# A change to a kernel

A Trainium2 kernel in raw Bass for eight cores. Each change is traced through the code before it is run; then its result is given, and at the end why.

## The inputs

From the reference program:

~~~python
kernel_name = 'mk_seq_preln_d1_jaxref_1024_3f6bd9'
def setup_inputs(seed: int = 0):
    np.random.seed(seed)
    _w = jnp.asarray
    def _L0_attn_setup():
        import jax, jax.numpy as jnp
        import numpy as np
        import math
        DK = 1024
        key = jax.random.key(seed)
        k1, k2 = jax.random.split(key)
        x = jax.random.normal(k1, (4, 2048, 1024), dtype=jnp.float32)
        W = jax.random.normal(k2, (1024, 3 * DK), dtype=jnp.float32) * (1.0 / math.sqrt(1024))
        b = jnp.zeros((3 * DK,), dtype=jnp.float32)
        return {'x': x, 'W': W, 'b': b}
    _L0_attn_in = _L0_attn_setup()
    def _L0_ffn_setup():
        import jax, jax.numpy as jnp
        import numpy as np
        D = 1024
        F = 1024
        E = 8
        K = 2
        B, T = (2, 2048)
        def _moe_forward(x, router_w, w1, w2, shared_gate_up, shared_down, shared_gate_w):
            b, t, d = x.shape
            xf = x.reshape(-1, d)
            n = xf.shape[0]
            logits = xf @ router_w
            probs = jax.nn.softmax(logits, axis=-1)
            topw, topi = jax.lax.top_k(probs, K)
            combine = jnp.zeros((n, E), dtype=probs.dtype).at[jnp.arange(n)[:, None], topi].add(topw)
            h = jax.nn.silu(jnp.einsum('nd,edf->nef', xf, w1))
            ye = jnp.einsum('nef,efd->ned', h, w2)
            routed = jnp.einsum('ne,ned->nd', combine, ye)
            gu = xf @ shared_gate_up
            gate, up = (gu[:, :F], gu[:, F:])
            shared = jax.nn.silu(gate) * up @ shared_down
            shared = jax.nn.sigmoid(xf @ shared_gate_w) * shared
            return (routed + shared).reshape(b, t, d)
        key = jax.random.key(seed)
        ks = jax.random.split(key, 7)
        std = 0.02
        x = jax.random.normal(ks[0], (B, T, D), dtype=jnp.float32)
        router_w = jax.random.normal(ks[1], (D, E), dtype=jnp.float32) * std
        w1 = jax.random.normal(ks[2], (E, D, F), dtype=jnp.float32) * std
        w2 = jax.random.normal(ks[3], (E, F, D), dtype=jnp.float32) * std
        shared_gate_up = jax.random.normal(ks[4], (D, 2 * F), dtype=jnp.float32) * std
        shared_down = jax.random.normal(ks[5], (F, D), dtype=jnp.float32) * std
        shared_gate_w = jax.random.normal(ks[6], (D, 1), dtype=jnp.float32) * std
        return {'x': x, 'router_w': router_w, 'w1': w1, 'w2': w2, 'shared_gate_up': shared_gate_up, 'shared_down': shared_down, 'shared_gate_w': shared_gate_w}
    _L0_ffn_in = _L0_ffn_setup()
    _d = {
        "L0_attn_x": _L0_attn_in["x"],
        "L0_attn_W": _L0_attn_in["W"],
        "L0_attn_b": _L0_attn_in["b"],
        "L0_ffn_router_w": _L0_ffn_in["router_w"],
        "L0_ffn_w1": _L0_ffn_in["w1"],
        "L0_ffn_w2": _L0_ffn_in["w2"],
        "L0_ffn_shared_gate_up": _L0_ffn_in["shared_gate_up"],
        "L0_ffn_shared_down": _L0_ffn_in["shared_down"],
        "L0_ffn_shared_gate_w": _L0_ffn_in["shared_gate_w"],
    }
    _x0 = _d["L0_attn_x"]
    _d["L0_attn_x"] = jax.random.normal(jax.random.fold_in(jax.random.key(seed), 1), (2, 8192, 1024), dtype=_x0.dtype)
    del _x0
    return _d
~~~

## The kernel

This version passes the check below. Parts that the changes do not touch are left out, as marked.

~~~python
import numpy as np
import concourse.bass as bass
import concourse.mybir as mybir
from concourse.bass_utils import run_bass_kernel_spmd
F32 = mybir.dt.float32
BF16 = mybir.dt.bfloat16
U32 = mybir.dt.uint32
AF = mybir.ActivationFunctionType
ALU = mybir.AluOpType
AX = mybir.AxisListType
D = 1024
NT = 16
NKB = 8
SEQ = 8192
NEG_BIG = -9.0e15
EPS = 1e-5
NP = 4
NS = 39
TX_AT = 11
NXG = 6
NYB = 4
SPILL = 6
CAST_AT = 3
STREAMS = 3
PLACES = 2048
TILE_OF = [(s % STREAMS) * (NS // STREAMS) + s // STREAMS for s in range(NS)]
UNITS = [(kb, t) for kb in range(NKB) for t in range(2 * kb, NT)]
NU = len(UNITS)
FIRST = {kb: UNITS.index((kb, 2 * kb)) for kb in range(NKB)}
LAST = {kb: UNITS.index((kb, NT - 1)) for kb in range(NKB)}
PROJECT_AT = {1: 1, 3: 2, 4: 3, 5: 4, 7: 5, 8: 6, 9: 7}
FILLERS = {73: [(0, 0)], 74: [(0, 1), (0, 2)], 75: [(1, 0)], 76: [(1, 1)], 77: [(1, 2)], 78: [(2, 0), (2, 1)], 79: [(2, 2)]}
def halves(x):
    kb, t = UNITS[x]
    return 1 if t == 2 * kb else 2
class Once:
    def __init__(self, e):
        self.e = e
        self.seen = {}
    def wait_ge(self, sem, value):
        if value > self.seen.get(id(sem), 0):
            self.seen[id(sem)] = value
            self.e.wait_ge(sem, value)
class Job:
    def __init__(self, name, row, key, xn, xt):
        self.name, self.row, self.key, self.xn, self.xt = name, row, key, xn, xt
        self.next = None
        self.load_no = self.stats_no = self.norm_no = self.turn_no = None
def build_program():
    nc = bass.Bass("TRN2", target_bir_lowering=False, dynamic_dma_scratch_size=8192)
    def dram(name, shape, dty=F32, kind="ExternalInput"):
        return nc.dram_tensor(name, shape, dty, kind=kind).ap()
    xkv = dram("xkv", [SEQ, D])
    wqt = dram("wqt", [8, 128, 1024])
    wkt = dram("wkt", [8, 128, 1024])
    wvh = dram("wvh", [128, 8192])
    bqk = dram("bqk", [128, 16])
    bvh = dram("bvh", [1, D])
    maskh = dram("maskh", [128, 512], BF16)
    rwgh = dram("rwgh", [128, 72])
    consth = dram("consth", [128, 145])
    identh = dram("identh", [128, 256], BF16)
    w1p = dram("w1p", [8, 128, 8192])
    w2p = dram("w2p", [8, 128, 8192])
    wguh = dram("wguh", [8, 128, 2048])
    dwh = dram("dwh", [128, 8192])
    out = dram("out", [NT * 128 + 128, D], kind="ExternalOutput")
    wb1 = dram("wb1", [1024, 8192], BF16, kind="Internal")
    wb2 = dram("wb2", [1024, 8192], BF16, kind="Internal")
    xs_rows = dram("xs_rows", [8 * PLACES, 516], U32, kind="Internal")
    base = (nc.sbuf_base + 63) // 64 * 64
    def at(name, cols, dty, off):
        return nc.alloc_sbuf_tensor_at(name, [128, cols], dty, offset=base + off)
    O = [at(f"O{t}", 1024, F32, 4096 * t) for t in range(NT)]
    QT = at("QT", 8 * 2048, BF16, 65536)
    XT = [at("XT0", 8192, BF16, 98304), at("XT1", 8192, BF16, 131072)]
    XN = [at("XN0", 8192, BF16, 114688), at("XN1", 8192, BF16, 147456)]
    M = at("M", 8192, BF16, 163840)
    WV = at("WV", 8192, BF16, 163840)
    xr = at("xr", 1024, F32, 188416)
    P = [at(f"P{i}", 1024, BF16, 192512 + 2048 * i) for i in range(NP)]
    PT = [at(f"PT{i}", 1024, BF16, 200704 + 2048 * i) for i in range(3)]
# ... lines 83 to 94 left out
    def small(name, cols, dty=F32):
        nbytes = (cols * (2 if dty == BF16 else 4) + 31) // 32 * 32
        t = at(name, cols, dty, small_at[0])
        small_at[0] += nbytes
        return t
    WQF = [at(f"WQF{i}", 1024, F32, 65536 + 4096 * i) for i in range(8)]
    WKF = [at(f"WKF{i}", 1024, F32, 131072 + 4096 * i) for i in range(8)]
    WQT = at("WQT", 8192, BF16, 0)
    WKT = at("WKT", 8192, BF16, 16384)
    bvs = at("bvs", 512, F32, 204800)
    HB = at("HB", 8 * 2048, BF16, 98304)
    W1 = [at("W10", 8192, BF16, 131072), at("W11", 8192, BF16, 65536), at("W12", 8192, BF16, 163840)]
    W2 = [at("W20", 8192, BF16, 147456), at("W21", 8192, BF16, 81920), at("W22", 8192, BF16, 180224)]
    DW = at("DW", 8192, BF16, 180224)
    XG = [at(f"XG{i}", 516, U32, (196608 if i < 3 else 98304 + 24576 - 3 * 2080) + 2080 * i) for i in range(NXG)]
    XTG = [at(f"XTG{i}", 1024, BF16, 202848 + 2048 * i) for i in range(2)]
    HS = [at(f"HS{i}", 1024, BF16, 98304 + 2048 * i) for i in range(2)]
    HT = [at(f"HT{i}", 1024, BF16, 102400 + 2048 * i) for i in range(2)]
    YB = [at(f"YB{i}", 1024, F32, 106496 + 4096 * i) for i in range(NYB)]
    big = [at(f"big{i}", NS * 8, F32, 196608 + 1248 * i) for i in range(2)]
    gu_at = [98304 + 20480, 98304 + 24576, 98304 + 28672, 163840, 167936, 172032, 176128, 147456]
    WGU = [at(f"WGU{i}", 2048, BF16, gu_at[i]) for i in range(8)]
    SG = [at(f"SG{i}", 512, BF16, 204800 + 1024 * i) for i in range(2)]
# ... lines 118 to 126 left out
    st = [small(f"st{i}", 12) for i in range(4)]
    mvr = [small(f"mvr{i}", 6) for i in range(4)]
    mv = [v[:, 0:2] for v in mvr]
    rs = [v[:, 2:4] for v in mvr]
    nb = [v[:, 4:5] for v in mvr]
    shift = [v[:, 5:6] for v in mvr]
    s_q = small("s_q", NT)
    nm = small("nm", NT * 2)
    den = small("den", NT)
    lb = small("lb", 4)
    ebias = small("ebias", 4)
    corr = small("corr", 4)
    lsum = small("lsum", 4)
    invl = small("invl", 2)
    rwg = small("rwg", 72, BF16)
    const = small("const", 145)
    iota8, io16, lt8 = const[:, 0:8], const[:, 8:24], const[:, 24:88]
    tile_of, pcol, trash, tokid = const[:, 88:127], const[:, 127:128], const[:, 128:129], const[:, 129:145]
    ident2 = small("ident2", 256, BF16)
    ident, before_me = ident2[:, 0:128], ident2[:, 128:256]
    lg = [small(f"lg{i}", 9) for i in range(2)]
    m8 = [small(f"m8{i}", 8) for i in range(2)]
    ix8 = [small(f"ix8{i}", 8, U32) for i in range(2)]
    pe8 = [small(f"pe8{i}", 8) for i in range(2)]
    etc = [small(f"etc{i}", 8) for i in range(2)]
    ixf = [v[:, 0:2] for v in etc]
    e3 = [v[:, 2:5] for v in etc]
    rsm = [v[:, 5:8] for v in etc]
    oh = [small(f"oh{i}", 16) for i in range(2)]
    ohs = [small(f"ohs{i}", 8, BF16) for i in range(2)]
    pos = [small(f"pos{i}", 8) for i in range(2)]
    picked = [small(f"picked{i}", 16) for i in range(2)]
    rank = [small(f"rank{i}", 2) for i in range(2)]
    run = small("run", 8)
    places = small("places", NT * 2, U32)
    XF = [small(f"XF{i}", 516, U32) for i in range(3)]
    xf_rows = [v[:, 0:512].bitcast(BF16) for v in XF]
    n_tiles, tile0, tile1 = small("n_tiles", 8), small("tile0", 8), small("tile1", 8)
    es, valid = small("es", NS), small("valid", NS)
    of_tile, n_of, row_of, same = [at(name, NS, F32, 207872 + 160 * i) for i, name in
                                   enumerate(("of_tile", "n_of", "row_of", "same"))]
    xidx, widx, tix = small("xidx", NS, U32), small("widx", NS, U32), small("tix", NS, U32)
    coef = small("coef", NS)
    tmp2 = at("tmp2", NS * 2, F32, 208512)
    g_sb = small("g_sb", NT)
    assert base + small_at[0] <= nc.sbuf_usable_end, (base + small_at[0], nc.sbuf_usable_end)
    psum = lambda name: nc.alloc_psum_tensor(name, [128, 1024], F32)
    sp = [psum("sp0"), psum("sp1")]
    po = [psum("po0"), psum("po1")]
    bank = [sp[0][:, 0:512], sp[0][:, 512:1024], sp[1][:, 0:512], sp[1][:, 512:1024],
            po[0][:, 0:512], po[0][:, 512:1024], po[1][:, 0:512], po[1][:, 512:1024]]
    ring = bank[4:8]
    ring_bf = [v.bitcast(BF16) for v in ring]
    S = nc.alloc_semaphore
    def many(name, k):
        return [S(f"{name}{i}") for i in range(k)]
    d_bqk, d_mask, d_const, d_rw, d_bv = S("d_bqk"), S("d_mask"), S("d_const"), S("d_rw"), S("d_bv")
    d_w = many("d_wqk", 8)
    d_wk = many("d_wkh", 8)
    d_wl = many("d_wkl", 8)
    d_stage = {key: S("st_%s%d" % key) for key in stage}
    d_xr, d_wv, d_dw, d_out, d_spill, d_back = S("d_xr"), S("d_wv"), S("d_dw"), S("d_out"), S("d_spill"), S("d_back")
    d_gu = many("d_gu", 8)
    d_w1 = many("d_w1", STREAMS)
    d_w2 = many("d_w2", STREAMS)
    d_cast = S("d_cast")
    d_rows = many("d_rows", 3)
    d_xg = many("d_xg", NXG)
    d_sum = many("d_sum", NYB)
    s_m, s_uw = S("s_m"), S("s_uw")
    s_pj, s_sq, s_qk, s_av = S("s_pj"), S("s_sqm"), S("s_qk"), S("s_av")
    s_wv, s_lg, s_gu, s_dp = S("s_wv"), S("s_lg"), S("s_gu"), S("s_dp")
    s_rk, s_tx, s_g1, s_th, s_g2 = S("s_rk"), S("s_tx"), S("s_g1"), S("s_th"), S("s_g2")
    s_tn, s_pt, s_at, s_xf = S("s_tn"), S("s_pt"), S("s_at"), S("s_xf")
    v_const, v_sel, v_bv, v_bqk = S("v_const"), S("v_sel"), S("v_bv"), S("v_bqk")
    v_m, v_uw, v_st, v_mv, v_nb = S("v_m"), S("v_uw"), S("v_st"), S("v_mv"), S("v_nb")
    v_qt, v_sq, v_mk, v_mx, v_nm, v_o = S("v_qt"), S("v_sq"), S("v_mk"), S("v_mx"), S("v_nm"), S("v_o")
    v_iv, v_r, v_rt, v_hb, v_y = S("v_iv"), S("v_r"), S("v_rt"), S("v_hb"), S("v_y")
    v_w, a_w = S("v_w"), S("a_w")
    v_pt, v_xf = S("v_pt"), S("v_xf")
    v_tab, v_tx, v_th, v_rf, v_cf = S("v_tab"), S("v_tx"), S("v_th"), S("v_rf"), S("v_cf")
    a_tn, a_at, a_sh = S("a_tn"), S("a_at"), S("a_sh")
    a_m, a_qt, a_ln, a_rs, a_xn = S("a_m"), S("a_qt"), S("a_ln"), S("a_rs"), S("a_xn")
    a_eb, a_ex, a_co, a_dn = S("a_eb"), S("a_ex"), S("a_co"), S("a_dn")
# ... lines 211 to 251 left out
    def in_steps(jobs):
        out_ = []
        for i in range(len(jobs) + 2):
            if i < len(jobs):
                out_.append(("stats", jobs[i]))
            if 0 <= i - 1 < len(jobs):
                out_.append(("norm", jobs[i - 1]))
            if 0 <= i - 2 < len(jobs):
                out_.append(("turn", jobs[i - 2]))
        return out_
    START = in_steps([kv[0, j] for j in range(5)])
    TURN_FIRST = [kv[0, j] for j in (0, 4, 1, 2)]
    MORE = in_steps([kv[0, j] for j in range(5, 8)] + [own[2], own[3]])
    RETIRE = {}
# ... lines 266 to 273 left out
    NX = max(RETIRE) + 1
    for x in RETIRE:
        RETIRE[x].sort(key=lambda v: ("d", "c", "xf", "b", "at", "a").index(v[0]))
    NORMS = {x: [] for x in range(NX)}
# ... lines 278 to 298 left out
    def turns_of(steps):
        return [jb for what, jb in steps if what == "turn"]
    def turns_early(x):
        if x == 0:
            return turns_of(MORE)
        return turns_of(NORMS[x - 1]) if 0 < x and x - 1 not in LAST.values() else []
    def turns_late(x):
        return turns_of(NORMS[x]) if x in LAST.values() else []
    RT = 19
    TAB = 23
# ... lines 309 to 311 left out
    def count_steps(steps):
        for what, jb in steps:
            if what == "stats":
                jb.stats_no = counts["stats"]
                counts["stats"] += 1
            elif what == "norm":
                jb.norm_no = counts["norm"]
                counts["norm"] += 1
    def count_turn(jb):
        jb.turn_no = counts["turn"]
        counts["turn"] += 1
        ring_no["tn", jb.name] = len(ring_no)
    def count_project(p):
        for d2 in range(8):
            ring_no["pj", p, d2] = len(ring_no)
        ring_no["sq", p] = len(ring_no)
# ... lines 328 to 369 left out
    def normed(jb):
        return a_xn, jb.norm_no + 1
    def turned(jb):
        return a_tn, jb.turn_no + 1
    def spilled(n):
        return d_spill, 16 * n
    def stats_free(n):
        return a_xn, norm_of_stats[n - 4] + 1 if n >= 4 else 0
    def block_done(kb):
        return s_av, 2 * LAST[kb] + 2
    def projected(p):
        return s_sq, p + 1
    def pt_done(x):
        return v_pt, x + 1
    def at_done(t):
        return a_at, t + 1
    def xf_done(t):
        return v_xf, t + 1
    def p_read(n):
        if n < 0:
            return s_pt, 0
        kind, i = p_users[n]
        return {"soft": s_pt, "a": s_at}[kind], i + 1
# ... lines 393 to 406 left out
    def rows_scattered(n):
        if n < 3:
            return d_bv, 80
        return d_rows[n % 3], 32 * (n // 3)
    def gu_done(fc):
        return s_gu, 2 * (max(gu_no[fc, g] for g in range(4)) + 1)
    def co(x):
        return x - FIRST[1] + 1
    def previous(x):
        kb, t = UNITS[x]
        return UNITS.index((kb - 1, t))
    last_of_tile = [UNITS.index((t // 2, t)) for t in range(NT)]
    def sync_program(e):
        w = Once(e)
        def load(jb):
            e.dma_start(out=stage[jb.key][:], in_=xkv[jb.row:jb.row + 128, :]).then_inc(d_stage[jb.key], 16)
        def load_next(jb):
            if jb.next is not None:
                w.wait_ge(*normed(jb))
                load(jb.next)
        def load_xr(t):
            row = (t // 2) * 1024 + (t % 2) * 512
            if t > 0:
                w.wait_ge(v_r, 2 * t)
            e.dma_start(out=xr[:], in_=xkv[row:row + 128, :]).then_inc(d_xr, 16)
        e.dma_start(out=bqk_sb[:], in_=bqk).then_inc(d_bqk, 16)
        for c in range(8):
# ... lines 434 to 446 left out
        e.dma_start(out=mask[:], in_=maskh).then_inc(d_mask, 16)
        e.dma_start(out=const[:], in_=consth).then_inc(d_const, 16)
        w.wait_ge(v_const, 3)
        for i in range(4):
# ... lines 451 to 456 left out
        for x in range(NX):
            if PROJECT_AT.get(x) == 7:
                load_xr(0)
            for what, t in RETIRE.get(x, []):
                if what == "b" and t + 1 < NT:
                    load_xr(t + 1)
                elif what == "xf" and t < SPILL:
# ... lines 464 to 481 left out
                if what == "norm":
                    load_next(jb)
        for t in range(SPILL):
            w.wait_ge(*spilled(SPILL))
            w.wait_ge(*normed(kv[7, t + 4 if t < 4 else t - 2]))
            e.dma_start(out=O[t][:], in_=out[t * 128:(t + 1) * 128, :]).then_inc(d_back, 16)
        for t in range(NT):
            w.wait_ge(v_y, t + 1)
            e.dma_start(out=out[t * 128:(t + 1) * 128, :], in_=O[t][:]).then_inc(d_out, 16)
        e.wait_ge(d_out, 16 * NT)
    def pool_program(e):
        w = Once(e)
        def load_gu(fc):
            e.dma_start(out=WGU[fc][:], in_=wguh[fc]).then_inc(d_gu[fc], 16)
        last_row = e.to_reg(1023)
        def cast_piece(n):
            ex, c = n // 8, n % 8
            src, dst = (w1p, wb1) if c < 4 else (w2p, wb2)
            c = c % 4 * 2048
            e.dma_start(out=dst[ex * 128:ex * 128 + 128, c:c + 2048], in_=src[ex][:, c:c + 2048]).then_inc(d_cast, 16)
        def scatter_rows(t):
            w.wait_ge(v_rt, RT * (t + 1))
            w.wait_ge(a_xn, retire_norm[t] + 1)
            w.wait_ge(d_bv, 80)
            for k in range(2):
                e.indirect_dma_start(xs_rows, bass.IndirectOffsetOnAxis(ap=places[:, 2 * t + k:2 * t + k + 1], axis=0),
                                     XF[t % 3][:], None).then_inc(d_rows[t % 3], 16)
        def gather_rows(s):
            if s >= NXG:
                w.wait_ge(s_tx, s - NXG + 1)
                w.wait_ge(v_cf, s - NXG + 1)
            e.indirect_dma_start(XG[s % NXG][:], None, xs_rows,
                                 bass.IndirectOffsetOnAxis(ap=xidx[:, s:s + 1], axis=0)).then_inc(d_xg[s % NXG], 16)
        def load_w1(s):
            q = s % STREAMS
            e.indirect_dma_start(W1[q][:], None, wb1, bass.IndirectOffsetOnAxis(ap=widx[:, s:s + 1], axis=0),
                                 bounds_check=last_row, oob_is_err=False).then_inc(d_w1[q], 16)
        def load_w2(s):
            q = s % STREAMS
            e.indirect_dma_start(W2[q][:], None, wb2, bass.IndirectOffsetOnAxis(ap=widx[:, s:s + 1], axis=0),
                                 bounds_check=last_row, oob_is_err=False).then_inc(d_w2[q], 16)
        def add_to_out(s):
            w.wait_ge(a_y, s + 1)
            w.wait_ge(v_cf, s + 1)
            w.wait_ge(d_out, 16 * NT)
            if s > 0:
                w.wait_ge(d_sum[(s - 1) % NYB], 16 * ((s - 1) // NYB + 1))
            e.indirect_dma_start(out, bass.IndirectOffsetOnAxis(ap=tix[:, s:s + 1], axis=0), YB[s % NYB][:], None,
                                 compute_op=ALU.add).then_inc(d_sum[s % NYB], 16)
        e.dma_start(out=rwg[:], in_=rwgh).then_inc(d_rw, 16)
        for x in range(NX):
            if PROJECT_AT.get(x) == 7:
                w.wait_ge(*projected(7))
                e.dma_start(out=WV[:], in_=wvh).then_inc(d_wv, 16)
            if x - 2 == LAST[6]:
                w.wait_ge(*block_done(6))
                for fc in range(3):
                    load_gu(fc)
            for what, t in RETIRE.get(x, []):
                if what == "d":
                    scatter_rows(t)
            if CAST_AT <= x < CAST_AT + 64:
                w.wait_ge(a_ex, x)
                cast_piece(x - CAST_AT)
        w.wait_ge(s_wv, 2 * NT)
        for fc in range(3, 7):
            load_gu(fc)
# ... lines 549 to 551 left out
        w.wait_ge(*normed(kv[7, 7]))
        w.wait_ge(v_r, 2 * NT)
        for n in range(len(p_users) - NP, len(p_users)):
            w.wait_ge(*p_read(n))
        e.dma_start(out=DW[:], in_=dwh).then_inc(d_dw, 16)
        for t in range(NT - 3, NT):
            w.wait_ge(*rows_scattered(t + 3))
        w.wait_ge(v_tab, TAB)
# ... lines 560 to 568 left out
        load_w1(2)
        w.wait_ge(s_dp, NT)
        for s in range(3, NXG):
            gather_rows(s)
        load_w2(2)
        for s in range(NS + 1):
            if s + NXG < NS:
                gather_rows(s + NXG)
            if s + 3 < NS:
                w.wait_ge(s_g1, 2 * s + 2)
                load_w1(s + 3)
            if s >= 1 and s + 2 < NS:
                w.wait_ge(s_g2, s)
                load_w2(s + 2)
            if s >= 1:
                add_to_out(s - 1)
        for s in range(NS - NYB, NS):
            e.wait_ge(d_sum[s % NYB], 16 * (s // NYB + 1))
    def vector_program(e):
        w = Once(e)
        def stats(buf, n, sem, value):
            z = n % 4
            w.wait_ge(sem, value)
            w.wait_ge(*stats_free(n))
            e.bn_stats(out=st[z][:, 0:6], in_=buf[:, 0:512])
            e.bn_stats(out=st[z][:, 6:12], in_=buf[:, 512:1024]).then_inc(v_st, 1)
            w.wait_ge(v_st, n + 1)
            e.bn_aggr(out=mv[z], in_=st[z][:]).then_inc(v_mv, 1)
            w.wait_ge(v_mv, n + 1)
            e.tensor_scalar(out=nb[z], in0=mv[z][:, 0:1], scalar1=-1.0, scalar2=None, op0=ALU.mult).then_inc(v_nb, 1)
        def norm_steps(steps):
            for what, jb in steps:
                if what == "stats":
                    stats(stage[jb.key], jb.stats_no, d_stage[jb.key], 16 * jb.load_no)
        def project(p):
            w.wait_ge(v_uw, 1)
            for d2 in range(0, 8, 2):
                i = ring_no["pj", p, d2] % 4
                w.wait_ge(s_pj, 8 * p + d2 + 1)
                e.tensor_scalar(out=QT[:, d2 * 2048 + p * 256:d2 * 2048 + p * 256 + 256], in0=ring[i][:, 0:256],
                                scalar1=u_sb[:, d2:d2 + 1], scalar2=None, op0=ALU.add).then_inc(v_qt, 1)
            w.wait_ge(s_sq, p + 1)
            w.wait_ge(v_uw, 3)
            e.tensor_scalar(out=s_q[:, 2 * p:2 * p + 2], in0=ring[ring_no["sq", p] % 4][:, 0:2], scalar1=b0[:], scalar2=None,
                            op0=ALU.add).then_inc(v_sq, 1)
        def softmax(x):
            kb, t = UNITS[x]
# ... lines 616 to 618 left out
            if t // 2 == kb:
                w.wait_ge(d_mask, 16)
                e.tensor_tensor(out=sp[j][:, n - 512:n], in0=sp[j][:, n - 512:n], in1=mask[:],
                                op=ALU.add).then_inc(v_mk, 1)
                w.wait_ge(v_mk, t + 1)
            e.reduce_max(lb[:, z:z + 1], sp[j][:, 0:n], axis=AX.X, negate=True).then_inc(v_mx, 1)
            new = nm[:, 2 * t + kb % 2:2 * t + kb % 2 + 1]
            old = nm[:, 2 * t + (kb + 1) % 2:2 * t + (kb + 1) % 2 + 1]
# ... lines 627 to 636 left out
        def turned_p(x):
            n = 512 * halves(x)
            w.wait_ge(s_pt, x + 1)
            if x == 2:
                w.wait_ge(v_bv, 2)
            if x >= 3:
                w.wait_ge(s_av, 2 * (x - 3) + 2)
            e.tensor_copy(PT[x % 3][:, 0:n], ring_bf[ring_no["pt", x] % 4][:, 0:n]).then_inc(v_pt, 1)
        def turned_xf(t):
            w.wait_ge(s_xf, t + 1)
            w.wait_ge(s_wv, 2 * t + 2)
            e.tensor_copy(qt_cols(t), ring_bf[ring_no["xf", t] % 4].rearrange("p (d n) -> p d n", d=8)).then_inc(v_xf, 1)
        def av(x):
            kb, t = UNITS[x]
            z = x % 4
            for h in range(2):
# ... lines 653 to 662 left out
                else:
                    w.wait_ge(a_co, co(x))
                    w.wait_ge(v_o, 2 * previous(x) + h + 1)
                    e.scalar_tensor_tensor(out=dst, in0=dst, scalar=corr[:, z:z + 1], in1=ring[i],
                                           op0=ALU.mult, op1=ALU.add).then_inc(v_o, 1)
        def retire_a(t):
            w.wait_ge(a_dn, last_of_tile[t] + 1)
            if t > 1:
                w.wait_ge(a_ab, t - 1)
            e.reciprocal(invl[:, t % 2:t % 2 + 1], den[:, t:t + 1]).then_inc(v_iv, 1)
        def retire_b(t):
            for h in range(2):
                i = ring_no["wv", t, h] % 4
                dst = O[t][:, h * 512:h * 512 + 512]
                w.wait_ge(s_wv, 2 * t + h + 1)
                w.wait_ge(d_xr, 16 * (t + 1))
                w.wait_ge(a_ab, t + 1)
                e.tensor_tensor(out=dst, in0=ring[i], in1=xr[:, h * 512:h * 512 + 512], op=ALU.add).then_inc(v_r, 1)
            n = retire_stats[t]
            stats(O[t], n, v_r, 2 * t + 2)
        def retire_c(t):
# ... lines 684 to 693 left out
            e.tensor_scalar(out=rsm[i][:, 0:1], in0=m8[i][:, 0:1], scalar1=-1.0, scalar2=None,
                            op0=ALU.mult).then_inc(v_rt, 1)
            e.max_index(ix8[i][:], m8[i][:], lg[i][:, 0:8]).then_inc(v_rt, 1)
            w.wait_ge(v_rt, k + 4)
# ... lines 698 to 704 left out
            if t > 1:
                w.wait_ge(s_rk, t - 1)
            e.tensor_tensor(out=ohs[i][:], in0=oh[i][:, 0:8], in1=oh[i][:, 8:16], op=ALU.add).then_inc(v_rt, 1)
            w.wait_ge(a_rt, t + 1)
            e.reciprocal(rsm[i][:, 2:3], rsm[i][:, 1:2]).then_inc(v_rt, 1)
            e.tensor_scalar(out=g_sb[:, t:t + 1], in0=e3[i][:, 2:3], scalar1=1.0, scalar2=None,
                            op0=ALU.add).then_inc(v_rt, 1)
            w.wait_ge(v_rt, k + 8)
            w.wait_ge(*rows_scattered(t))
            e.tensor_scalar(out=row[:, 513:515], in0=e3[i][:, 0:2], scalar1=rsm[i][:, 2:3], scalar2=None,
                            op0=ALU.mult).then_inc(v_rt, 1)
            w.wait_ge(v_rt, k + 9)
            e.reciprocal(g_sb[:, t:t + 1], g_sb[:, t:t + 1]).then_inc(v_rt, 1)
            w.wait_ge(v_rt, k + 10)
            e.tensor_tensor(out=row[:, 513:514], in0=row[:, 513:514], in1=row[:, 514:515],
                            op=ALU.subtract).then_inc(v_rt, 1)
            e.tensor_copy(row[:, 512:513], tokid[:, t:t + 1]).then_inc(v_rt, 1)
            e.tensor_copy(row[:, 515:516], ixf[i][:, 0:1]).then_inc(v_rt, 1)
        def retire_d(t):
            i = t % 2
# ... lines 725 to 728 left out
            counted = ring[ring_no["rk", t] % 4]
            e.tensor_tensor(out=pos[i][:], in0=counted[:, 0:8], in1=run[:], op=ALU.add).then_inc(v_rt, 1)
            w.wait_ge(v_rt, k + 15)
            e.tensor_tensor(out=run[:], in0=counted[:, 8:16], in1=run[:], op=ALU.add).then_inc(v_rt, 1)
            e.tensor_tensor(out=picked[i][:].rearrange("p (k e) -> p k e", k=2),
                            in0=oh[i][:].rearrange("p (k e) -> p k e", k=2),
                            in1=pos[i][:].unsqueeze(1).to_broadcast([128, 2, 8]), op=ALU.mult).then_inc(v_rt, 1)
            w.wait_ge(v_rt, k + 17)
            e.reduce_sum(rank[i][:], picked[i][:].rearrange("p (k e) -> p k e", k=2), axis=AX.X).then_inc(v_rt, 1)
            w.wait_ge(v_rt, k + 18)
            e.scalar_tensor_tensor(out=places[:, 2 * t:2 * t + 2], in0=ixf[i][:], scalar=float(PLACES), in1=rank[i][:],
                                   op0=ALU.mult, op1=ALU.add).then_inc(v_rt, 1)
        def tables():
            b0_, b1_ = big[0][:], big[1][:]
            se = lambda v: v.rearrange("p (s e) -> p s e", e=8)
            by_e = lambda v: v.unsqueeze(1).to_broadcast([128, NS, 8])
            by_s = lambda v: v.unsqueeze(2).to_broadcast([128, NS, 8])
            for n in range(len(p_users) - NP, len(p_users)):
                w.wait_ge(*p_read(n))
            w.wait_ge(*block_done(7))
            w.wait_ge(v_rt, RT * NT)
            e.tensor_tensor(out=b0_[:, 0:128].rearrange("p (e k) -> p e k", e=8),
                            in0=run[:].unsqueeze(2).to_broadcast([128, 8, 16]),
                            in1=io16.unsqueeze(1).to_broadcast([128, 8, 16]), op=ALU.is_gt).then_inc(v_tab, 1)
            w.wait_ge(v_tab, 1)
            e.reduce_sum(n_tiles[:], b0_[:, 0:128].rearrange("p (e k) -> p e k", e=8), axis=AX.X).then_inc(v_tab, 1)
            w.wait_ge(v_tab, 2)
            e.tensor_tensor(out=b1_[:, 0:64].rearrange("p (e k) -> p e k", e=8),
                            in0=n_tiles[:].unsqueeze(1).to_broadcast([128, 8, 8]),
                            in1=lt8.rearrange("p (e k) -> p e k", e=8), op=ALU.mult).then_inc(v_tab, 1)
            w.wait_ge(v_tab, 3)
            e.reduce_sum(tile0[:], b1_[:, 0:64].rearrange("p (e k) -> p e k", e=8), axis=AX.X).then_inc(v_tab, 1)
            w.wait_ge(v_tab, 4)
            e.tensor_tensor(out=tile1[:], in0=tile0[:], in1=n_tiles[:], op=ALU.add).then_inc(v_tab, 1)
            w.wait_ge(v_tab, 5)
            e.tensor_tensor(out=se(b0_), in0=by_e(tile1[:]), in1=by_s(tile_of), op=ALU.is_le).then_inc(v_tab, 1)
            w.wait_ge(v_tab, 6)
            e.reduce_sum(es[:], se(b0_), axis=AX.X).then_inc(v_tab, 1)
            w.wait_ge(v_tab, 7)
            e.tensor_scalar(out=es[:], in0=es[:], scalar1=7.0, scalar2=None, op0=ALU.min).then_inc(v_tab, 1)
            w.wait_ge(v_tab, 8)
            e.tensor_tensor(out=same[:, 3:NS], in0=es[:, 3:NS], in1=es[:, 0:NS - 3], op=ALU.is_equal).then_inc(v_tab, 1)
            e.tensor_scalar(out=widx[:, 0:3], in0=es[:, 0:3], scalar1=128.0, scalar2=pcol, op0=ALU.mult,
                            op1=ALU.add).then_inc(v_tab, 1)
            e.tensor_scalar(out=tmp2[:, 3:NS], in0=es[:, 3:NS], scalar1=128.0, scalar2=pcol, op0=ALU.mult,
                            op1=ALU.add).then_inc(v_tab, 1)
            w.wait_ge(v_tab, 11)
            e.scalar_tensor_tensor(out=widx[:, 3:NS], in0=same[:, 3:NS], scalar=65536.0, in1=tmp2[:, 3:NS],
                                   op0=ALU.mult, op1=ALU.add).then_inc(v_tab, 1)
            e.tensor_tensor(out=se(b0_), in0=by_e(iota8), in1=by_s(es[:]), op=ALU.is_equal).then_inc(v_tab, 1)
            w.wait_ge(v_tab, 13)
            e.tensor_tensor(out=se(b1_), in0=se(b0_), in1=by_e(tile0[:]), op=ALU.mult).then_inc(v_tab, 1)
            w.wait_ge(v_tab, 14)
            e.reduce_sum(of_tile[:], se(b1_), axis=AX.X).then_inc(v_tab, 1)
            w.wait_ge(v_tab, 15)
            e.tensor_tensor(out=se(b1_), in0=se(b0_), in1=by_e(run[:]), op=ALU.mult).then_inc(v_tab, 1)
            e.tensor_tensor(out=of_tile[:], in0=tile_of, in1=of_tile[:], op=ALU.subtract).then_inc(v_tab, 1)
            w.wait_ge(v_tab, 17)
            e.reduce_sum(n_of[:], se(b1_), axis=AX.X).then_inc(v_tab, 1)
            e.tensor_scalar(out=row_of[:], in0=of_tile[:], scalar1=128.0, scalar2=pcol, op0=ALU.mult,
                            op1=ALU.add).then_inc(v_tab, 1)
            w.wait_ge(v_tab, 19)
            e.tensor_tensor(out=valid[:], in0=row_of[:], in1=n_of[:], op=ALU.is_lt).then_inc(v_tab, 1)
            w.wait_ge(v_tab, 20)
            e.tensor_scalar(out=n_of[:], in0=n_of[:], scalar1=-1.0, scalar2=0.0, op0=ALU.add, op1=ALU.max).then_inc(v_tab, 1)
            w.wait_ge(v_tab, 21)
            e.tensor_tensor(out=row_of[:], in0=row_of[:], in1=n_of[:], op=ALU.min).then_inc(v_tab, 1)
            w.wait_ge(v_tab, 22)
            e.scalar_tensor_tensor(out=xidx[:], in0=es[:], scalar=float(PLACES), in1=row_of[:], op0=ALU.mult,
                                   op1=ALU.add).then_inc(v_tab, 1)
        def row_facts(s):
            g = XG[s % NXG][:].bitcast(F32)
            w.wait_ge(d_xg[s % NXG], 16 * (s // NXG + 1))
            e.scalar_tensor_tensor(out=tmp2[:, 2 * s:2 * s + 1], in0=g[:, 515:516], scalar=es[:, s:s + 1], in1=g[:, 513:514],
                                   op0=ALU.is_equal, op1=ALU.mult)
            e.scalar_tensor_tensor(out=tmp2[:, 2 * s + 1:2 * s + 2], in0=g[:, 512:513], scalar=trash, in1=valid[:, s:s + 1],
                                   op0=ALU.subtract, op1=ALU.mult).then_inc(v_rf, 1)
            w.wait_ge(v_rf, s + 1)
            e.tensor_tensor(out=coef[:, s:s + 1], in0=tmp2[:, 2 * s:2 * s + 1], in1=g[:, 514:515], op=ALU.add)
            e.tensor_scalar(out=tix[:, s:s + 1], in0=tmp2[:, 2 * s + 1:2 * s + 2], scalar1=trash, scalar2=None,
                            op0=ALU.add).then_inc(v_cf, 1)
        def turned_x(s):
            w.wait_ge(s_tx, s + 1)
            if s >= 2:
                w.wait_ge(s_g1, 2 * s - 2)
            e.tensor_copy(XTG[s % 2][:], bank[2].bitcast(BF16)).then_inc(v_tx, 1)
        def turned_h(s):
            w.wait_ge(s_th, s + 1)
            if s >= 2:
                w.wait_ge(s_g2, s - 1)
            e.tensor_copy(HT[s % 2][:], bank[3].bitcast(BF16)).then_inc(v_th, 1)
        def gate_up(fc, g):
            n = gu_no[fc, g]
            w.wait_ge(s_gu, 2 * n + 2)
            w.wait_ge(a_sg, n + 1)
            w.wait_ge(*block_done(6))
            if fc >= 5:
                w.wait_ge(*gu_done(fc - 5))
            e.tensor_tensor(out=HB[:, fc * 2048 + g * 512:fc * 2048 + g * 512 + 512], in0=SG[n % 2][:],
                            in1=sp[n % 2][:, 512:1024], op=ALU.mult).then_inc(v_hb, 1)
        e.memset(eps[:], EPS).then_inc(v_const, 1)
        e.memset(ones[:], 1.0).then_inc(v_const, 1)
# ... lines 831 to 840 left out
        e.tensor_copy(bqk_bf[:], bqk_sb[:]).then_inc(v_bqk, 1)
        e.tensor_tensor(out=bb[:], in0=bqk_sb[:, 0:8], in1=bqk_sb[:, 8:16], op=ALU.mult).then_inc(v_bqk, 1)
        w.wait_ge(v_bqk, 2)
        e.tensor_copy(bb_bf[:], bb[:]).then_inc(v_bqk, 1)
# ... lines 845 to 850 left out
        for half in range(2):
            for b in range(0, 8, 2):
                w.wait_ge(s_m, 8 * half + b + 1)
                e.tensor_scalar(out=M[:, b * 1024 + half * 512:b * 1024 + half * 512 + 512], in0=bank[b],
                                scalar1=1.0 / 32.0, scalar2=None, op0=ALU.mult).then_inc(v_m, 1)
        w.wait_ge(d_bv, 80)
        e.tensor_copy(bvr[:], bvs[:]).then_inc(v_bv, 1)
        w.wait_ge(v_bv, 1)
        e.tensor_tensor(out=bvr[64:128, :], in0=bvs[64:128, :], in1=bvr[64:128, :], op=ALU.subtract).then_inc(v_bv, 1)
        w.wait_ge(s_uw, 2)
        e.tensor_scalar(out=u_sb[:], in0=bank[0][:, 0:8], scalar1=1.0 / 32.0, scalar2=None, op0=ALU.mult).then_inc(v_uw, 1)
        e.tensor_scalar(out=w_bf[:], in0=bank[1][:, 0:8], scalar1=1.0 / 32.0, scalar2=None, op0=ALU.mult).then_inc(v_uw, 1)
        w.wait_ge(s_uw, 3)
        e.tensor_scalar(out=b0[:], in0=bank[2][:, 0:1], scalar1=1.0 / 32.0, scalar2=None, op0=ALU.mult).then_inc(v_uw, 1)
        project(0)
        norm_steps(MORE)
# ... lines 867 to 884 left out
        for t in range(NT):
# ... lines 886 to 889 left out
            e.scalar_tensor_tensor(out=O[t][:], in0=po[t % 2][:], scalar=g_sb[:, t:t + 1], in1=O[t][:],
                                   op0=ALU.mult, op1=ALU.add).then_inc(v_y, 1)
            if t == TX_AT:
                for s in range(2):
# ... lines 894 to 901 left out
    def scalar_program(e):
# ... lines 903 to 944 left out
        def turned_at(t):
            w.wait_ge(s_at, t + 1)
            w.wait_ge(s_qk, last_of_tile[t] + 1)
            e.activation(out=qt_cols(t), in_=ring_bf[ring_no["at", t] % 4].rearrange("p (d n) -> p d n", d=8),
                         func=AF.Identity).then_inc(a_at, 1)
        def project(p):
            w.wait_ge(v_uw, 1)
            for d2 in range(1, 8, 2):
                i = ring_no["pj", p, d2] % 4
                w.wait_ge(s_pj, 8 * p + d2 + 1)
                e.activation(out=QT[:, d2 * 2048 + p * 256:d2 * 2048 + p * 256 + 256], in_=ring[i][:, 0:256],
                             func=AF.Identity, bias=u_sb[:, d2:d2 + 1]).then_inc(a_qt, 1)
# ... lines 957 to 981 left out
        def retire_a(t):
            w.wait_ge(v_iv, t + 1)
            w.wait_ge(v_o, 2 * last_of_tile[t] + 2)
            w.wait_ge(*p_read(p_no["a", t] - NP))
            e.activation(out=P[p_no["a", t] % NP][:], in_=O[t][:], func=AF.Identity,
                         scale=invl[:, t % 2:t % 2 + 1]).then_inc(a_ab, 1)
        def retire_b(t):
            norm(O[t], xf_rows[t % 3], retire_stats[t], retire_norm[t], *rows_scattered(t))
        def retire_c(t):
            i = t % 2
            w.wait_ge(v_rt, RT * t + 3)
            e.activation(out=pe8[i][:], in_=lg[i][:, 0:8], func=AF.Exp, bias=rsm[i][:, 0:1], accum_out=rsm[i][:, 1:2])
            e.activation(out=e3[i][:, 0:2], in_=m8[i][:, 0:2], func=AF.Exp, bias=rsm[i][:, 0:1])
            e.activation(out=e3[i][:, 2:3], in_=lg[i][:, 8:9], func=AF.Exp, scale=-1.0).then_inc(a_rt, 1)
        def gate(fc, g):
            n = gu_no[fc, g]
            w.wait_ge(s_gu, 2 * n + 1)
            if n >= 2:
                w.wait_ge(v_hb, n - 1)
            w.wait_ge(s_av, 2 * NU)
            w.wait_ge(*pt_done(NU - 1))
            e.activation(out=SG[n % 2][:], in_=sp[n % 2][:, 0:512], func=AF.Silu).then_inc(a_sg, 1)
# ... lines 1004 to 1039 left out
            turned_rows(turns_late(x))
        for n in range(sum(map(len, FILLERS.values())), 32):
            gate(*gu_order[n])
        w.wait_ge(s_dp, NT)
        for s in range(NS + 1):
            if s < NS:
                for h in range(2):
                    w.wait_ge(s_g1, 2 * s + h + 1)
                    if s >= 2:
                        w.wait_ge(s_th, s - 1)
                    e.activation(out=HS[s % 2][:, h * 512:h * 512 + 512], in_=bank[h], func=AF.Silu).then_inc(a_h, 1)
            if s >= 1:
                w.wait_ge(s_g2, s)
                w.wait_ge(v_cf, s)
                if s > NYB:
                    w.wait_ge(d_sum[(s - 1) % NYB], 16 * ((s - 1 - NYB) // NYB + 1))
                e.activation(out=YB[(s - 1) % NYB][:], in_=po[(s - 1) % 2][:], func=AF.Identity,
                             scale=coef[:, s - 1:s]).then_inc(a_y, 1)
    def tensor_program(e):
        w = Once(e)
        def project(p):
            if p == 0:
                jobs = [kv[0, 0], kv[0, 4]]
                x4 = XT[0][:].rearrange("p (h d n) -> p h d n", h=2, d=8)
                rhs = lambda d: x4[:, :, d, 0:128]
                lhs = lambda d, a: x4[:, a, d, 0:128]
            else:
                jobs = [own[2 * p], own[2 * p + 1]]
                at0 = (p % 4) * 2048
                rhs = lambda d: XT[1][:, at0 + d * 256:at0 + d * 256 + 256]
                lhs = lambda d, a: XT[1][:, at0 + d * 256 + a * 128:at0 + d * 256 + a * 128 + 128]
# ... lines 1071 to 1087 left out
            mm.then_inc(s_sq, 1)
        def turn(n, rows, k, done):
            w.wait_ge(d_const, 32)
            w.wait_ge(*ring_emptied(n - 4))
            for c in range(k):
                mm = e.transpose(ring_bf[n % 4][:, c * 128:c * 128 + 128], rows[:, c * 128:c * 128 + 128], ident)
            mm.then_inc(done, 1)
        def turn_rows(jobs):
            for jb in jobs:
                w.wait_ge(*normed(jb))
                turn(ring_no["tn", jb.name], jb.xn, 8, s_tn)
        def turn_p(x):
            w.wait_ge(a_ex, x + 1)
            turn(ring_no["pt", x], P[p_no["soft", x] % NP], 4 * halves(x), s_pt)
        def turn_at(t):
            w.wait_ge(a_ab, t + 1)
            turn(ring_no["at", t], P[p_no["a", t] % NP], 8, s_at)
        def turn_xf(t):
            w.wait_ge(a_xn, retire_norm[t] + 1)
            turn(ring_no["xf", t], xf_rows[t % 3], 8, s_xf)
# ... lines 1108 to 1139 left out
        def retire_b(t):
            w.wait_ge(*at_done(t))
            w.wait_ge(d_wv, 16)
            w.wait_ge(v_bv, 2)
            w.wait_ge(v_sel, 6)
            for h in range(2):
                n = ring_no["wv", t, h]
                w.wait_ge(*ring_emptied(n - 4))
                for d in range(8):
                    e.matmul(ring[n % 4], QT[:, d * 2048 + t * 128:d * 2048 + t * 128 + 128],
                             WV[:, d * 1024 + h * 512:d * 1024 + h * 512 + 512], start=(d == 0), stop=False)
                e.matmul(ring[n % 4], sel[h][:], bvr[:], start=False, stop=True).then_inc(s_wv, 1)
        def retire_c(t):
            w.wait_ge(*xf_done(t))
            w.wait_ge(d_rw, 16)
            n = ring_no["lg", t]
            w.wait_ge(*ring_emptied(n - 4))
            for d in range(8):
                mm = e.matmul(ring[n % 4][:, 0:9], QT[:, d * 2048 + t * 128:d * 2048 + t * 128 + 128],
                              rwg[:, d * 9:d * 9 + 9], start=(d == 0), stop=(d == 7))
            mm.then_inc(s_lg, 1)
        def retire_d(t):
            w.wait_ge(v_rt, RT * t + 7)
            w.wait_ge(d_const, 32)
            n = ring_no["rk", t]
            w.wait_ge(*ring_emptied(n - 4))
            e.matmul(ring[n % 4][:, 0:8], before_me, ohs[t % 2][:], start=True, stop=True)
            e.matmul(ring[n % 4][:, 8:16], ones[:], ohs[t % 2][:], start=True, stop=True).then_inc(s_rk, 1)
        def turn_x(s):
            w.wait_ge(d_xg[s % NXG], 16 * (s // NXG + 1))
            if s > 0:
                w.wait_ge(v_tx, s)
            rows = XG[s % NXG][:, 0:512].bitcast(BF16)
            for d in range(8):
                mm = e.transpose(bank[2].bitcast(BF16)[:, d * 128:d * 128 + 128], rows[:, d * 128:d * 128 + 128], ident)
            mm.then_inc(s_tx, 1)
        def turn_h(s):
            w.wait_ge(a_h, 2 * s + 2)
            if s > 0:
                w.wait_ge(v_th, s)
            for c in range(8):
                mm = e.transpose(bank[3].bitcast(BF16)[:, c * 128:c * 128 + 128], HS[s % 2][:, c * 128:c * 128 + 128], ident)
            mm.then_inc(s_th, 1)
        def into_hidden(s):
            w.wait_ge(v_tx, s + 1)
            w.wait_ge(d_w1[s % STREAMS], 16 * (s // STREAMS + 1))
            for h in range(2):
                if s > 0:
                    w.wait_ge(a_h, 2 * s - 1 + h)
                for d in range(8):
                    mm = e.matmul(bank[h], XTG[s % 2][:, d * 128:d * 128 + 128],
                                  W1[s % STREAMS][:, d * 1024 + h * 512:d * 1024 + h * 512 + 512],
                                  start=(d == 0), stop=(d == 7))
                mm.then_inc(s_g1, 1)
        def out_of_hidden(s):
            w.wait_ge(v_th, s + 1)
            w.wait_ge(d_w2[s % STREAMS], 16 * (s // STREAMS + 1))
            if s < 2:
                w.wait_ge(v_y, NT)
            else:
                w.wait_ge(a_y, s - 1)
# ... lines 1201 to 1270 left out
        for t in range(NT):
# ... lines 1272 to 1281 left out
            if t == TX_AT:
                w.wait_ge(v_hb, 32)
                turn_x(0)
                turn_x(1)
        for s in range(NS + 1):
            if s < NS:
                into_hidden(s)
            if s >= 1:
                out_of_hidden(s - 1)
            if s < NS:
                turn_h(s)
            if s + 2 < NS:
                turn_x(s + 2)
    with nc.Block() as block:
        @block.sync
        def _(e):
            sync_program(e)
        @block.gpsimd
        def _(e):
            pool_program(e)
        @block.vector
        def _(e):
            vector_program(e)
        @block.scalar
        def _(e):
            scalar_program(e)
        @block.tensor
        def _(e):
            tensor_program(e)
    return nc
def _tiles(c):
    return [c] + [s for s in range(4) if s != c]
def _mask_for(c):
    m = np.zeros((128, 512), np.float32)
    i = np.arange(128)[:, None]
    j = np.arange(128)[None, :]
    for n, s in enumerate(_tiles(c)):
        if s == c:
            m[:, n * 128:(n + 1) * 128] = np.where(j <= i, 0.0, NEG_BIG)
        elif s > c:
            m[:, n * 128:(n + 1) * 128] = NEG_BIG
    return m
def _prep_shared(W, b, router_w, w1, w2, sgu, sdown, sgw):
    f = lambda a: np.asarray(a, np.float32)
    W, b = f(W), f(b)
    rows = lambda a: np.ascontiguousarray(a.reshape(8, 128, -1).transpose(1, 0, 2).reshape(128, -1))
    wqt = np.ascontiguousarray(W[:, :1024].T).reshape(8, 128, 1024)
    wkt = np.ascontiguousarray(W[:, 1024:2048].T).reshape(8, 128, 1024)
    wvh = rows(W[:, 2048:3072])
    bqk = np.ascontiguousarray(np.concatenate([b[0:1024].reshape(8, 128).T, b[1024:2048].reshape(8, 128).T], 1))
    bvh = np.ascontiguousarray(b[2048:3072].reshape(1, 1024))
    rwgh = rows(np.concatenate([f(router_w), f(sgw)], axis=1))
    w1p = np.ascontiguousarray(f(w1).reshape(8, 8, 128, 1024).transpose(0, 2, 1, 3).reshape(8, 128, 8192))
    w2p = np.ascontiguousarray(f(w2).reshape(8, 8, 128, 1024).transpose(0, 2, 1, 3).reshape(8, 128, 8192))
    wguh = np.ascontiguousarray(f(sgu).reshape(8, 128, 2, 8, 128).transpose(3, 1, 0, 2, 4).reshape(8, 128, 2048))
    p = np.arange(128, dtype=np.float32)[:, None]
    row = lambda a: np.broadcast_to(np.asarray(a, np.float32).reshape(1, -1), (128, np.asarray(a).size))
    consth = np.ascontiguousarray(np.concatenate([
        row(np.arange(8)), row(128 * np.arange(16)), row(np.arange(8)[None, :] < np.arange(8)[:, None]),
        row(TILE_OF), p, p + NT * 128, p + 128 * np.arange(NT, dtype=np.float32)[None]], 1), np.float32)
    identh = np.concatenate([np.eye(128), np.triu(np.ones((128, 128)), 1)], 1)
    return dict(wqt=wqt, wkt=wkt, wvh=wvh, bqk=bqk, bvh=bvh, rwgh=rwgh, w1p=w1p, w2p=w2p, wguh=wguh,
                dwh=rows(f(sdown)), consth=consth,
                identh=identh)
def kernel(L0_attn_x, L0_attn_W, L0_attn_b, L0_ffn_router_w, L0_ffn_w1, L0_ffn_w2,
           L0_ffn_shared_gate_up, L0_ffn_shared_down, L0_ffn_shared_gate_w):
    import ml_dtypes
    x = np.asarray(L0_attn_x, np.float32)
    shared = _prep_shared(L0_attn_W, L0_attn_b, L0_ffn_router_w, L0_ffn_w1, L0_ffn_w2,
                          L0_ffn_shared_gate_up, L0_ffn_shared_down, L0_ffn_shared_gate_w)
    shared["identh"] = shared["identh"].astype(ml_dtypes.bfloat16)
    nc = build_program()
    in_maps = []
    for core in range(8):
        b, c = core // 4, core % 4
        xc = np.ascontiguousarray(x[b].reshape(16, 4, 128, 1024)[:, _tiles(c)].reshape(8192, 1024))
        in_maps.append(dict(xkv=xc, maskh=_mask_for(c).astype(ml_dtypes.bfloat16), **shared))
    res = run_bass_kernel_spmd(nc, in_maps, core_ids=list(range(8)))
    outf = np.empty((2, 8192, 1024), np.float32)
    for core in range(8):
        b, c = core // 4, core % 4
        o = np.asarray(res.results[core]["out"])[:NT * 128].reshape(16, 128, 1024)
        outf.reshape(2, 64, 128, 1024)[b, c::4] = o
    return outf
~~~

## The check

Each version is built for the chip and then run in the instruction-level simulator with its race detector on. The run must end, and the outputs must be finite and agree with the reference within bounds. A version can fail by a data race, a semaphore race, a deadlock, NaN or inf, wrong values, a read of memory that it has not written, or a refusal by the build. The simulator fills memory that was never written with NaN and refuses most reads of bytes that still belong to an earlier tile. The race detector takes semaphore waits and drains, with what follows from them, as order. Queue order serves between TensorE's matmuls and transposes, except in the row-tile case below; on another engine it does not order a compute instruction's write after an earlier compute instruction's read, whatever the distance. It also counts as data races, when nothing orders them, two engines on one PSUM bank and 32-partition quadrant, reads included; two matmuls from different row tiles of one tiling mode into one bank and quadrant; and two Pool instructions in which different Q7 cores both read or both write the same 16 partitions, the cores being counted from each operand's start partition. A wait on an engine's compute instruction covers its earlier compute instructions. Most reads of SBUF or PSUM bytes last written under another tensor's name are refused, padding included.

## Change 1, to the kernel above

~~~diff
--- before.py
+++ after.py
@@ -58,7 +58,7 @@
     bvh = dram("bvh", [1, D])
     maskh = dram("maskh", [128, 512], BF16)
     rwgh = dram("rwgh", [128, 72])
-    consth = dram("consth", [128, 145])
+    consth = dram("consth", [128, 147])
     identh = dram("identh", [128, 256], BF16)
     w1p = dram("w1p", [8, 128, 8192])
     w2p = dram("w2p", [8, 128, 8192])
@@ -139,9 +139,10 @@
     lsum = small("lsum", 4)
     invl = small("invl", 2)
     rwg = small("rwg", 72, BF16)
-    const = small("const", 145)
+    const = small("const", 147)
     iota8, io16, lt8 = const[:, 0:8], const[:, 8:24], const[:, 24:88]
     tile_of, pcol, trash, tokid = const[:, 88:127], const[:, 127:128], const[:, 128:129], const[:, 129:145]
+    trash_half = [const[:, 145:146], const[:, 146:147]]
     ident2 = small("ident2", 256, BF16)
     ident, before_me = ident2[:, 0:128], ident2[:, 128:256]
     lg = [small(f"lg{i}", 9) for i in range(2)]
@@ -165,7 +166,7 @@
     es, valid = small("es", NS), small("valid", NS)
     of_tile, n_of, row_of, same = [at(name, NS, F32, 207872 + 160 * i) for i, name in
                                    enumerate(("of_tile", "n_of", "row_of", "same"))]
-    xidx, widx, tix = small("xidx", NS, U32), small("widx", NS, U32), small("tix", NS, U32)
+    xidx, widx, tix = small("xidx", NS, U32), small("widx", NS, U32), small("tix", 2 * NS, U32)
     coef = small("coef", NS)
     tmp2 = at("tmp2", NS * 2, F32, 208512)
     g_sb = small("g_sb", NT)
@@ -192,7 +193,7 @@
     d_cast = S("d_cast")
     d_rows = many("d_rows", 3)
     d_xg = many("d_xg", NXG)
-    d_sum = many("d_sum", NYB)
+    d_sum = [many("d_suml", NYB), many("d_sumr", NYB)]
     s_m, s_uw = S("s_m"), S("s_uw")
     s_pj, s_sq, s_qk, s_av = S("s_pj"), S("s_sqm"), S("s_qk"), S("s_av")
     s_wv, s_lg, s_gu, s_dp = S("s_wv"), S("s_lg"), S("s_gu"), S("s_dp")
@@ -494,6 +495,7 @@
         def load_gu(fc):
             e.dma_start(out=WGU[fc][:], in_=wguh[fc]).then_inc(d_gu[fc], 16)
         last_row = e.to_reg(1023)
+        out_halves = out.rearrange("r (h c) -> (r h) c", h=2)
         def cast_piece(n):
             ex, c = n // 8, n % 8
             src, dst = (w1p, wb1) if c < 4 else (w2p, wb2)
@@ -524,11 +526,12 @@
             w.wait_ge(a_y, s + 1)
             w.wait_ge(v_cf, s + 1)
             w.wait_ge(d_out, 16 * NT)
-            if s > 0:
-                w.wait_ge(d_sum[(s - 1) % NYB], 16 * ((s - 1) // NYB + 1))
-            e.indirect_dma_start(out, bass.IndirectOffsetOnAxis(ap=tix[:, s:s + 1], axis=0), YB[s % NYB][:], None,
-                                 compute_op=ALU.add).then_inc(d_sum[s % NYB], 16)
-        e.dma_start(out=rwg[:], in_=rwgh).then_inc(d_rw, 16)
+            for h in range(2):
+                if s > 0:
+                    w.wait_ge(d_sum[h][(s - 1) % NYB], 16 * ((s - 1) // NYB + 1))
+                e.indirect_dma_start(out_halves, bass.IndirectOffsetOnAxis(ap=tix[:, 2 * s + h:2 * s + h + 1], axis=0),
+                                     YB[s % NYB][:, h * 512:h * 512 + 512], None,
+                                     compute_op=ALU.add).then_inc(d_sum[h][s % NYB], 16)
         for x in range(NX):
             if PROJECT_AT.get(x) == 7:
                 w.wait_ge(*projected(7))
@@ -583,7 +586,8 @@
             if s >= 1:
                 add_to_out(s - 1)
         for s in range(NS - NYB, NS):
-            e.wait_ge(d_sum[s % NYB], 16 * (s // NYB + 1))
+            for h in range(2):
+                e.wait_ge(d_sum[h][s % NYB], 16 * (s // NYB + 1))
     def vector_program(e):
         w = Once(e)
         def stats(buf, n, sem, value):
@@ -805,8 +809,10 @@
                                    op0=ALU.subtract, op1=ALU.mult).then_inc(v_rf, 1)
             w.wait_ge(v_rf, s + 1)
             e.tensor_tensor(out=coef[:, s:s + 1], in0=tmp2[:, 2 * s:2 * s + 1], in1=g[:, 514:515], op=ALU.add)
-            e.tensor_scalar(out=tix[:, s:s + 1], in0=tmp2[:, 2 * s + 1:2 * s + 2], scalar1=trash, scalar2=None,
-                            op0=ALU.add).then_inc(v_cf, 1)
+            for h in range(2):
+                done = e.tensor_scalar(out=tix[:, 2 * s + h:2 * s + h + 1], in0=tmp2[:, 2 * s + 1:2 * s + 2],
+                                       scalar1=trash_half[h], scalar2=2.0, op0=ALU.add, op1=ALU.mult)
+            done.then_inc(v_cf, 1)
         def turned_x(s):
             w.wait_ge(s_tx, s + 1)
             if s >= 2:
@@ -1052,7 +1058,8 @@
                 w.wait_ge(s_g2, s)
                 w.wait_ge(v_cf, s)
                 if s > NYB:
-                    w.wait_ge(d_sum[(s - 1) % NYB], 16 * ((s - 1 - NYB) // NYB + 1))
+                    for h in range(2):
+                        w.wait_ge(d_sum[h][(s - 1) % NYB], 16 * ((s - 1 - NYB) // NYB + 1))
                 e.activation(out=YB[(s - 1) % NYB][:], in_=po[(s - 1) % 2][:], func=AF.Identity,
                              scale=coef[:, s - 1:s]).then_inc(a_y, 1)
     def tensor_program(e):
@@ -1338,7 +1345,8 @@
     row = lambda a: np.broadcast_to(np.asarray(a, np.float32).reshape(1, -1), (128, np.asarray(a).size))
     consth = np.ascontiguousarray(np.concatenate([
         row(np.arange(8)), row(128 * np.arange(16)), row(np.arange(8)[None, :] < np.arange(8)[:, None]),
-        row(TILE_OF), p, p + NT * 128, p + 128 * np.arange(NT, dtype=np.float32)[None]], 1), np.float32)
+        row(TILE_OF), p, p + NT * 128, p + 128 * np.arange(NT, dtype=np.float32)[None],
+        p + NT * 128, p + NT * 128 + 0.5], 1), np.float32)
     identh = np.concatenate([np.eye(128), np.triu(np.ones((128, 128)), 1)], 1)
     return dict(wqt=wqt, wkt=wkt, wvh=wvh, bqk=bqk, bvh=bvh, rwgh=rwgh, w1p=w1p, w2p=w2p, wguh=wguh,
                 dwh=rows(f(sdown)), consth=consth,
~~~

### Trace

1. The diff, hunk by hunk.
 - `consth` widens from 145 to 147 columns.
 - `const` widens to match, and `trash_half` names columns 145 and 146.
 - `tix` grows from NS to 2*NS U32 columns.
 - `d_sum` becomes two lists of NYB = 4 semaphores, one list per half.
 - `out_halves` views `out` as rows of 512.
 - `add_to_out` issues two half-row accumulating scatters. In the same hunk the line `e.dma_start(out=rwg[:], in_=rwgh).then_inc(d_rw, 16)` is deleted.
 - Pool's final waits loop over h.
 - `row_facts` writes two `tix` columns.
 - The scalar engine's `YB` reuse wait loops over h.
 - The host appends two constant columns.

2. Constants. The host columns are 8+16+64+39+1+1+16 = 145, and the two new ones make 147. That equals the `dram` shape and the tile. Column 145 is `p + 2048` and column 146 is `p + 2048.5`. Both are written by the one `const` load, before any Pool or Vector use late in the program. Shapes agree.

3. Space. `const`: 580 bytes rounds up to 608, and 588 bytes also rounds up to 608. `tix`: 156 rounds to 160, and 312 rounds to 320. Growth is 160 bytes per partition. The starting value of `small_at` is on left-out lines, so the total cannot be formed. The growth is small, and the printed lines give no sign of a refusal.

4. Semaphores. Four more are allocated. The printed groups (24 weight semaphores in `d_w`, `d_wk` and `d_wl`, 3 each in `d_w1`, `d_w2` and `d_rows`, 8 `d_gu`, 6 `d_xg`, 8 in the new `d_sum`, and the single ones) stay below the 256 on the core, of which some are reserved. The `stage` count is left out.

5. `tix` values. `tmp2[:, 2*s+1]` is `(token - trash) * valid`. For a valid token 300 on partition 5, trash = 2053, so tmp2 = -1753. For h=0, (-1753 + 2053) * 2 = 600. For h=1, (-1753 + 2053.5) * 2 = 601. For an invalid row on partition 127, 0 + 2175 gives 4350, and 0 + 2175.5 gives 4351. All are exact in fp32. `out` has 2048 + 128 = 2176 rows, so `out_halves` has 4352, and the largest index, 4351, is in bounds. Row 2r+h is columns h*512 to h*512+511 of row r, matching the `YB` slice. Values hold.

6. `row_facts` order. `w.wait_ge(v_rf, s + 1)` precedes both `tix` writes. `done` is the h=1 instruction, and its increment of `v_cf` covers the earlier h=0 write and the `coef` write, since the check says a wait on an engine's compute instruction covers its earlier compute instructions. Columns for s=0 are 0,1; for s=19, 38,39; for s=38, 76,77, the last of 78. The operand form (a pointer scalar in SBUF and an immediate, ADD then MULT) mixes the two scalar kinds as the `widx` lines do. Legal.

7. `add_to_out` waits. At s=0 there is no `d_sum` wait. At s=1 half h waits `d_sum[h][0]` for 16, so each half follows its own predecessor. At s=20, `d_sum[h][19 % 4 = 3]` for 16*(19//4+1) = 80. At s=38, `d_sum[h][1]` for 16*(37//4+1) = 160. Do half 0 and half 1 of neighbouring trips collide? Even and odd rows of `out_halves` are disjoint bytes, so by address they do not. Whether the detector narrows an indirect destination by its index values is not something the printed lines settle.

8. `YB` reuse. The scalar engine at s=5 writes `YB[0]` and waits `d_sum[h][0]` for 16*(0//4+1) = 16 on both halves. At s=39 it writes `YB[38 % 4 = 2]` and waits for 16*(34//4+1) = 144, which is the ninth use, s=34. Both readers of the slot are covered. Pool's end waits take s=35..38 on both lists, so the last scatter of every slot is awaited.

9. The deleted line. Question: does anything still need the `rwg` load? On the tensor engine `retire_c(t)` has `w.wait_ge(d_rw, 16)` and then reads `rwg[:, d * 9:d * 9 + 9]` in its matmuls. Among printed lines, the only `then_inc(d_rw, 16)` and the only writer of `rwg` was the deleted line. `rwg` is BF16 and `rwgh` F32, so the load casts, and the Trainium skill's DMA page ties a casting DMA to GpSimd, which is where it stood.

10. Could a left-out line also raise `d_rw`? Left-out parts exist in `sync_program` and `pool_program`. The diff adds no replacement load. A second load already present in the passing version would make `wait_ge(d_rw, 16)` satisfiable by either of two increments, a race the check reports, and that version passes. So the deleted load was the sole source.

11. Following it. `d_rw` stays at 0. The tensor engine reaches the first `retire_c`, t=0, after `xf_done(0)`, and waits there for ever. `s_lg` for t=0 never rises. The routing values on Vector, which build on `lg`, stop, so `v_rt` never reaches RT = 19, and Pool's `scatter_rows(0)` waits on `v_rt`. Attention units queued behind that point on the tensor engine never issue, so `v_y` never counts to 16 and sync's output stores never go. `d_out` never reaches 256. No other path increments `d_rw`, so no schedule escapes.

12. Could something else come first? The new scatters, the `tix` writes and the `YB` waits all lie after the routing tables, which the stop prevents. The read of unwritten `rwg` lies behind the wait, so it never executes. Earlier work is unaltered except for the two spare `const` columns.

13. Weighing. The half-row scatter traces cleanly by address. Its one open point, the detector's treatment of unordered halves, is unreachable. The lost `rwg` load is certain on every schedule: the tensor engine waits for `d_rw` at the first `retire_c` and the run is expected to stop in deadlock.

Verdict before the run: it deadlocks (chance of passing: 3 in 100).

### Result

The version deadlocked.

~~~text
DeadlockException: Deadlock detected!
simulate(): machine quiescent with 5 timeline(s) still parked — deadlock:
  Core 0: PE is stuck at I-9244 (EventSemaphore, just before kernel.py:1165): d_rw (Sem103) is 0 and must be >= 16. Nothing found on this core adds to it.
  Core 0: ACT is stuck at I-5219 (EventSemaphore, just before kernel.py:999): v_rt (Sem223) is 0 and must be >= 3. DVE I-1959 (TensorCopy, kernel.py:694) would add 1, but comes 1 instruction after I-1958, where DVE is stuck; 303 more instructions would add to it.
  Core 0: DVE is stuck at I-1958 (EventSemaphore, just before kernel.py:694): s_lg (Sem194) is 0 and must be >= 1. PE I-9253 (Matmult, kernel.py:1165) would add 1, but comes 9 instructions after I-9244, where PE is stuck; 15 more instructions would add to it.
  Core 0: SP is stuck at I-311 (EventSemaphore, just before kernel.py:423): a_xn (Sem242) is 33 and must be >= 34. ACT I-5232 (Activation, kernel.py:922) would add 1, but comes 13 instructions after I-5219, where ACT is stuck; 60 more instructions would add to it.
  Core 0: PL is stuck at I-505 (EventSemaphore, just after kernel.py:503): v_rt (Sem223) is 0 and must be >= 19. DVE I-1959 (TensorCopy, kernel.py:694) would add 1, but comes 1 instruction after I-1958, where DVE is stuck; 303 more instructions would add to it.
~~~

## Trying a fix

Steps 9 to 11 found this fault. The message confirms it: PE waits at I-9244 for `d_rw` to be 16, it is 0, and nothing found adds to it. The repair must supply the casting `rwg` load on Pool, ahead of its unit loop.

~~~diff
--- before.py
+++ after.py
@@ -533,4 +533,5 @@
                                      YB[s % NYB][:, h * 512:h * 512 + 512], None,
                                      compute_op=ALU.add).then_inc(d_sum[h][s % NYB], 16)
+        e.dma_start(out=rwg[:], in_=rwgh).then_inc(d_rw, 16)
         for x in range(NX):
             if PROJECT_AT.get(x) == 7:
~~~

The restored load fills `rwg` and raises `d_rw` to 16 once, so the first `retire_c` proceeds and the four other engines' waits can be met in turn. No space or semaphore is added. The risk is what the deadlock hid: the two halves of one trip are unordered, and a detector that takes an indirect destination as the whole of `out` would report a race. Their real bytes are disjoint, which makes a pass somewhat likelier. Chance of passing: 70 in 100.

The patched version passed the check.

The run confirms that the restored load ends the deadlock, and with it the half-row scatters reached the check's end and passed; the patched version was not run on a chip. The patch cures the fault, adds no wait and gives up no part of the change. The pass does not prove any other hunk alone. No other printed place has lost its load.

## Why change 1 failed

The rule that decides the case comes from the code and the message: a wait whose only increment is removed never ends, however the engines are scheduled. Before the change, one Pool line ahead of the `x` loop both wrote `rwg` and raised `d_rw`, which kept `retire_c` safe.

A chip would hang too (not run). The Trainium skill's hang guide names an unsatisfiable set of semaphore waits as a usual cause.

The trace in hindsight. The trace's forecast was right. Step 9 decided it, pairing the deleted load with the wait in `retire_c`; step 11 followed it to the stop. Recounted: 147 columns, 312 bytes for `tix`, indices 600, 601 and 4351, and the `d_sum` waits of 80, 160 and 144 all hold.

Step 10 argued past left-out lines, and its premise is too wide. A second increment of `d_rw` is no race where it is ordered after the wait, or after the increment that the wait counted, so the earlier version's pass did not rule out a second load. The conclusion still holds: the message finds nothing that adds to `d_rw`. Step 3's total could not be formed, but the program was built and simulated. Step 7 left open whether half scatters of neighbouring trips are reported as a race; the patched version keeps them and passed the check, which settles that for the detector only.

To carry over. When a hunk rewrites the end of a helper, check whether a statement directly after it was deleted too: for every removed `then_inc`, look for the waits on that semaphore and for another writer of the buffer.
